# A change to a kernel

A Trainium2 kernel in raw Bass. Each change is traced through the code before it is run; then its result is given, and at the end why.

## The inputs

From the reference program:

~~~python
kernel_name = 'mk_gnn_preln_d4_gnn_r64_623f81'
~~~

The reference program's inputs, by name, type and shape:

~~~text
x: float32 [100000, 64]
src: int32 [25000]
dst: int32 [25000]
edge_attr_32: float32 [25000, 32]
edge_weight: float32 [25000]
edge_weight1: float32 [25000, 1]
L0_gnn_W3: float32 [128, 64]
L0_gnn_b3: float32 [128]
L0_gnn_W4: float32 [64, 128]
L0_gnn_b4: float32 [64]
L1_gnn_t: float32 [1]
L2_gnn_u: float32 [16, 1]
L2_gnn_W1: float32 [97, 128]
L2_gnn_b1: float32 [128]
L2_gnn_W2: float32 [128, 64]
L2_gnn_b2: float32 [64]
L3_gnn_W: float32 [64, 128]
L3_gnn_b: float32 [64]
~~~

## The kernel

This version passes the check below. Parts that the changes do not touch are left out, as marked.

~~~python
import concourse.bass as bass
from concourse import mybir
from contextlib import ExitStack
N, C, E = 100000, 64, 25000
HID = 128
ATTR = 32
P = 125
T = E // P
U = 4
CE = U * P
CHUNKS = T // U
PAIRS = CHUNKS // 2
ND = N // P
# ... lines 14 to 19 left out
TW = C + 1
LISTS = 6
LIST_U = {k: 4 if k < 4 else 2 if k < 6 else 1 for k in range(2, LISTS + 1)}
U2 = max(LIST_U.values())
NR = P * 209
# ... lines 25 to 30 stand in the diff
        term.append(term[-1] * k)
    term.reverse()
    c = [1]
# ... lines 34 to 41 left out
    def __init__(self, eng, sem, base=0):
        self.eng, self.sem, self.base, self.n = eng, sem, base, 0
# ... lines 44 to 51 left out
def gnn(nc, x, src_pad, dst_pad, attr, w, w3t, b3, w4t, b4, t_in, u_in, w1, b1, w2, b2, wl3, bl3, ratios, out):
# ... lines 53 to 69 left out
    with ctx:
# ... lines 71 to 73 left out
            def sem(name):
                used.append(nc.alloc_semaphore(name))
                return used[-1]
# ... lines 77 to 83 left out
        sb = lambda name, shape, dt=f32: ctx.enter_context(nc.sbuf_tensor(name, shape, dt))
        two = [ctx.enter_context(nc.psum_tensor(f"banks{i}", [128, 2, 512], f32)) for i in range(4)]
        bank = [two[i // 2][:, i % 2, :] for i in range(8)]
        pool_went_on, pe_went_on = (ctx.enter_context(nc.semaphore(n)) for n in ("pool_went_on", "pe_went_on"))
        ident = sb("ident", [128, 128])
# ... lines 89 to 98 left out
        khl = sb("khl", [P, T, 3])
        place = sb("place", [P, ND])
        pos_f = sb("pos_f", [P, T])
# ... lines 102 to 108 stand in the diff
        b3_sb, b1_sb, b1u, bl3_sb = sb("b3_sb", [HID, 1]), sb("b1_sb", [HID, 1]), sb("b1u", [HID, 1]), sb("bl3_sb", [C, 1])
        b4B, b2B, c0B = sb("b4B", [P, C]), sb("b2B", [P, C]), sb("c0B", [P, C])
        rat = sb("rat", [P, TERMS + 1])
        tB, uB, scale = sb("tB", [P, 1]), sb("uB", [HID, 1]), sb("scale", [P, 1])
        eps = sb("eps", [P, 1])
        one = sb("one", [P, 1])
# ... lines 115 to 119 left out
        def brd(a, n, f=C):
            return a.unsqueeze(2).to_broadcast([P, n, f])
        def rows(a, n):
            return a.unsqueeze(1).to_broadcast([P, n, a.shape[-1]])
        def exists(n, m, k):
            return not isinstance(m, int) or 0 <= 2 * m + k < n
# ... lines 126 to 134 left out
        def ln_centre(dve, link, X, s, xc, n):
            link(dve.tensor_reduce(out=s, in_=X, axis=AX.X, op=ALU.add))
            return dve.scalar_tensor_tensor(out=xc, in0=brd(s, n), scalar=-1.0 / C, in1=X, op0=ALU.mult, op1=ALU.add)
        def ln_square(act, xc, sq):
            return act.activation(sq, xc, ACT.Square)
        def ln_var(dve, sq, v):
            return dve.tensor_reduce(out=v, in_=sq, axis=AX.X, op=ALU.add)
        def ln_std(act, v, sd):
            return act.activation(sd, v, ACT.Sqrt, bias=eps[:, :], scale=1.0 / C)
        def ln_relu(dve, link, sd, rs, xc, h, n):
            link(dve.reciprocal(rs, sd))
            return dve.scalar_tensor_tensor(out=h, in0=xc, scalar=0.0, in1=brd(rs, n), op0=ALU.max, op1=ALU.mult)
        def fwd(pe, ps, X, f, last_sem):
            pe.sem_inc(pe_went_on, 1)
# ... lines 149 to 154 stand in the diff
                ins = pe.transpose(ps[0:P, u * f:(u + 1) * f], S[0:f, u * P:(u + 1) * P], ident[0:f, 0:f])
            ins.then_inc(last_sem, 1)
        r3 = lambda a, n=U: a[:, :].rearrange("p (u f) -> p u f", u=n)
        def prows(ps, f=C):
            return ps[0:P, 0:U * f].rearrange("p (u f) -> p u f", f=f)
        with ExitStack() as st:
# ... lines 161 to 187 left out
            with nc.Block() as block:
                @block.sync
                def _(sp):
                    col = lambda a: a.rearrange("(n o) -> n o", o=1)
                    for dst_sb, a in (
# ... lines 193 to 199 stand in the diff
                            (b3_sb[:, :], col(b3)), (b1_sb[:, :], col(b1)), (bl3_sb[:, :], col(bl3)),
                            (b4B[:, :], b4.partition_broadcast(P)), (b2B[:, :], b2.partition_broadcast(P)),
                            (rat[:, :], ratios.partition_broadcast(P)), (tB[:, :], t_in.partition_broadcast(P)),
                            (uB[:, :], u_in[0, :].partition_broadcast(HID))):
# ... lines 204 to 215 left out
                    sp.wait_ge(same_moved, 32)
                    sp.wait_ge(filled, 16 * (4 + len(lists)))
# ... lines 218 to 224 stand in the diff
                    pool.memset(none[:, :], 0.0).then_inc(none_begun, 1)
                    pool.wait_ge(none_begun, 1)
# ... lines 227 to 229 left out
                    pool.memset(ident[:, :], 0.0).then_inc(built, 1)
# ... lines 231 to 250 left out
                def _(pe):
                    pe.wait_ge(head_ready, 1)
                    pe.matmul(bank[4][0:P, 0:C], h0[:, :], w2_sb[:, :], start=True, stop=True).then_inc(c0_mm, 1)
# ... lines 254 to 275 left out
                def _(dve):
# ... lines 277 to 285 left out
                    dve.wait_ge(loaded, NLOAD)
# ... lines 287 to 297 left out
                    dve.tensor_scalar(h0[:, :], b1u[:, 0:1].to_broadcast([HID, P]), 0.0, None, ALU.max).then_inc(head_ready, 1)
# ... lines 299 to 357 left out
            with ExitStack() as s2:
                sb, sem, sems = alloc(s2)
                GC = 2 * U
                GN = ND // GC
                UW = T // GN
                ixd, ixs = ([sb(f"{n}{b}", [P, UW], i32) for b in range(2)] for n in ("ixd", "ixs"))
                gvd, gvs = ([sb(f"{n}{b}", [P, UW * NW]) for b in range(2)] for n in ("gvd", "gvs"))
                sentinel = sb("sentinel", [1, 2])
                got, begun, pads, rlink = sems("got"), sem("begun"), sem("pads"), sem("index_link")
                words_link, xoc_r = sem("words_link"), sem("xoc_r")
                XB, Q, XO, XOC, H2, O = ([sb(f"dn_{n}{b}", [P, GC * C]) for b in range(2)] for n in ("xb", "q", "x1", "x1c", "h2", "o"))
                HX = [sb(f"dn_hx{b}", [P, GC, 2 * C]) for b in range(2)]
# ... lines 370 to 376 stand in the diff
                xb_r, q_r, x1_r, o_r, dl = sem("xb_r"), sem("q_r"), sem("x1_r"), sem("o_r"), [sem(f"dense_link{i}") for i in range(4)]
                rG = lambda a: r3(a, GC)
                node_cols = lambda a, g: a.rearrange("(p c) f -> p c f", p=P)[:, bass.ds(g * GC, GC), :]
                with nc.Block() as block:
                    @block.gpsimd
                    def _(pool):
                        pool.memset(sentinel[:, :], -1.0).then_inc(begun, 1)
                        def turn(m, k):
                            g = 2 * m + k
                            a = (k + 1) % 2
                            if exists(GN, m, k + 1):
# ... lines 388 to 390 left out
                                pool.sem_inc(pool_went_on, 1)
                                pool.tensor_tensor(out=rG(XB[a]), in0=X[a], in1=rows(b4B[:, :], GC), op=ALU.add).then_inc(xb_r, 1)
                            if exists(GN, m, k - 1):
# ... lines 394 to 396 left out
                                pool.sem_inc(pool_went_on, 1)
                                pool.tensor_tensor(out=rG(XOC[a]), in0=rG(XO[a]), in1=rows(c0B[:, :], GC), op=ALU.add).then_inc(xoc_r, 1)
                                cols = bass.ds((g - 1) * UW, UW)
                                pool.wait_ge(got[a], (m + (k - 1) // 2) * (32 * UW) + 32 * UW)
                                pool.sem_inc(pool_went_on, 1)
# ... lines 402 to 405 left out
                            if exists(GN, m, k + 1):
                                cols = bass.ds((g + 1) * UW, UW)
                                pool.sem_inc(pool_went_on, 1)
                                pool.tensor_copy(ixs[a][:, :], src_i[:, cols])
                                Chain(pool, rlink, g + 1).link(pool.tensor_copy(ixd[a][:, :], dst_i[:, cols]))
                                pool.sem_inc(pool_went_on, 1)
# ... lines 412 to 416 left out
                        pipeline(pool, turn, GN, 1, 1)
                    @block.sync
                    def _(sp):
# ... lines 420 to 423 left out
                        sp.dma_start(X[0], node_cols(x, 0)).then_inc(x_in[0], 16)
                        def turn(m, k):
                            g = 2 * m + k
                            b, q, a = k % 2, m + k // 2, (k - 1) % 2
                            if exists(GN, m, k - 1):
                                sp.wait_ge(q_r, g)
                                sp.dma_start(node_cols(qs, g - 1), rG(Q[a])).then_inc(q_stored[a], 16)
                            if exists(GN, m, k):
                                sp.wait_ge(h_r, g + 1)
                                sp.dma_start(node_cols(hx, g), HX[b][:, :, :]).then_inc(hx_stored[b], 16)
                            if exists(GN, m, k - 2):
                                sp.wait_ge(o_r, g - 1)
                                sp.dma_start(node_cols(h1, g - 2), rG(H2[b])).then_inc(h_stored[b], 16)
                                sp.dma_start(node_cols(out, g - 2), rG(O[b])).then_inc(o_stored[b], 16)
                            if exists(GN, m, k + 2):
                                if exists(GN, m, k):
                                    sp.wait_ge(hx_stored[b], q * 16 + 16)
                                    sp.wait_ge(hT_mm, g * 2 + 2)
                                    sp.wait_ge(xb_r, g + 1)
                                sp.dma_start(X[b], node_cols(x, g + 2)).then_inc(x_in[b], 16)
                        pipeline(sp, turn, GN, 2, 2, first=-1)
                        for stored in (q_stored, hx_stored, h_stored, o_stored):
                            for b in range(2):
                                sp.wait_ge(stored[b], 16 * (GN // 2))
                    @block.vector
                    def _(dve):
                        def turn(m, k):
                            g = 2 * m + k
                            b, a = k % 2, (k + 1) % 2
                            if exists(GN, m, k):
                                dve.wait_ge(squared[0], g + 1)
                                ln_var(dve, rG(SQ[0]), v_[0][:, :]).then_inc(var_r[0], 1)
                            if exists(GN, m, k - 2):
                                dve.wait_ge(squared[1], g - 1)
                                ln_var(dve, rG(SQ[1]), v_[1][:, :]).then_inc(var_r[1], 1)
                            if exists(GN, m, k):
                                ch = Chain(dve, dl[0], g * 2)
                                dve.wait_ge(std_r[0], g + 1)
                                ch.link(dve.reciprocal(rs_[0][:, :], sd_[0][:, :]))
                                ch.link(dve.tensor_tensor(out=rs_[0][:, :], in0=rs_[0][:, :], in1=words[:, bass.ds(g * GC, GC), 1], op=ALU.mult))
                                dve.scalar_tensor_tensor(out=H1[b], in0=rG(XC[0]), scalar=0.0, in1=brd(rs_[0][:, :], GC),
                                                         op0=ALU.max, op1=ALU.mult).then_inc(h_r, 1)
                            if exists(GN, m, k - 2):
                                ch = Chain(dve, dl[1], (g - 2) * 2)
                                dve.wait_ge(std_r[1], g - 1)
                                if exists(GN, m, k - 4):
                                    dve.wait_ge(h_stored[b], (m + (k - 4) // 2) * 16 + 16)
                                    dve.wait_ge(o_stored[b], (m + (k - 4) // 2) * 16 + 16)
                                ch.link(ln_relu(dve, ch.link, sd_[1][:, :], rs_[1][:, :], rG(XC[1]), rG(H2[b]), GC))
                                dve.wait_ge(xoc_r, g - 1)
                                dve.tensor_tensor(out=O[b][:, :], in0=H2[b][:, :], in1=XOC[b][:, :], op=ALU.add).then_inc(o_r, 1)
                            if exists(GN, m, k - 1):
                                dve.wait_ge(q_r, g)
                                dve.wait_ge(xb_r, g)
                                if exists(GN, m, k - 3):
                                    dve.wait_ge(xoc_r, g - 2)
                                dve.tensor_tensor(out=XO[a][:, :], in0=XB[a][:, :], in1=Q[a][:, :], op=ALU.add).then_inc(x1_r, 1)
# ... lines 481 to 494 left out
                        pipeline(dve, turn, GN, 1, 2)
                    @block.scalar
                    def _(act):
                        def turn(m, k):
                            if exists(GN, m, k):
                                act.wait_ge(var_r[0], 2 * m + k + 1)
                                ln_std(act, v_[0][:, :], sd_[0][:, :]).then_inc(std_r[0], 1)
                            if exists(GN, m, k - 2):
                                act.wait_ge(var_r[1], 2 * m + k - 1)
                                ln_std(act, v_[1][:, :], sd_[1][:, :]).then_inc(std_r[1], 1)
                            if exists(GN, m, k - 1):
                                b = (k - 1) % 2
                                act.wait_ge(q_mm, 2 * m + k)
                                if exists(GN, m, k - 3):
                                    act.wait_ge(q_stored[b], (m + (k - 3) // 2) * 16 + 16)
                                act.activation(Q[b][:, :], bank[4][0:P, 0:GC * C], ACT.Copy).then_inc(q_r, 1)
# ... lines 511 to 517 stand in the diff
                            if exists(GN, m, k):
                                for h in range(2):
                                    act.wait_ge(z_mm, (2 * m + k) * 2 + h + 1)
                                    act.activation(Z[h][:, :], bank[2 + h][0:HID, 0:CE], ACT.Relu, bias=b3_sb[:, :]).then_inc(z_r, 1)
                            if exists(GN, m, k - 1):
                                act.wait_ge(centred[1], 2 * m + k)
                                ln_square(act, XC[1][:, :], SQ[1][:, :]).then_inc(squared[1], 1)
                        pipeline(act, turn, GN, 1, 2)
                    @block.tensor
                    def _(pe):
                        def turn(m, k):
                            if not exists(GN, m, k):
# ... lines 530 to 546 stand in the diff
                                        in_offset=bass.IndirectOffsetOnAxis(ap=ix[:, u:u + 1], axis=0)).then_inc(sem_, 16)
        def scatter(pool, table, ix, rows_sb, f, sem_, limit=N):
            for u in range(U):
# ... lines 550 to 552 left out
        def list_count(dve, link, n, fits, pairs_f, count, tiles):
# ... lines 554 to 556 left out
            link(dve.tensor_reduce(out=pairs_f, in_=fits, axis=AX.X, op=ALU.add))
# ... lines 558 to 567 left out
        class Sort:
# ... lines 569 to 586 left out
            def one_hots(self, dve, m, k, i):
# ... lines 588 to 605 left out
                dve.sem_inc(self.src_free[i], 1)
# ... lines 607 to 617 left out
            def begin(self, pe):
                if self.first:
                    pe.sem_inc(self.place_added, 1)
# ... lines 621 to 636 left out
            def copy_places(self, act, c, i):
                act.wait_ge(self.place_added, c * 2 + i + 1)
                act.activation(place[:, :].rearrange("p (a c) -> p a c", a=2), self.run[0:P, :, 0:HALF], ACT.Copy)\
# ... lines 640 to 642 left out
        with ExitStack() as st:
            sb, sem, sems = alloc(st)
            XD, QSD = sb("x_dst", [P, T, C]), sb("qs_dst", [P, T, C])
# ... lines 646 to 652 stand in the diff
                    "ix_ready", "ixe_ready", "gathered", "mT", "scanned", "sums_back", "sum", "x_kept", "agg", "aT_mm", "aT", "z_mm", "z", "q_mm", "q", "q_kept", "sent"))
                m1 = sem("c1_zero")
                sort = Sort((sb, sem, sems), 0)
                col_bank, row_bank = bank[0], bank[1]
                with nc.Block() as block:
                    @block.gpsimd
                    def _(pool):
                        def gathers(m, k):
# ... lines 661 to 666 left out
                            pool.sem_inc(pool_went_on, 1)
                            gather(pool, GS[b], C, hx.rearrange("n (a f) -> (n a) f", a=2), ixs[b], got[b])
                            gather(pool, GD[b], 2 * C, hx, ixd[b], got[b])
                        def scatters(m, k):
                            b, q = k % 2, m + k // 2
                            pool.wait_ge(q_r[b], q + 1)
                            pool.wait_ge(ixe_r[b], q + 1)
                            pool.sem_inc(pool_went_on, 1)
# ... lines 675 to 682 left out
                    def _(dve):
# ... lines 684 to 687 left out
                        def turn(m, k):
# ... lines 689 to 701 left out
                            dve.tensor_tensor_scan(S[b][:, :], mask_d[0:C, bass.ds((2 * m + k) * CE, CE)], col_bank[0:C, 0:CE],
                                                   S[1 - b][:, CE - 1:CE], ALU.mult, ALU.add).then_inc(s_r[b], 1)
# ... lines 704 to 707 left out
                            dve.tensor_tensor(out=r3(A[b]), in0=own_rows[:, :, 0:C], in1=prows(row_bank), op=ALU.add).then_inc(sum_r[b], 1)
                            dve.wait_ge(sum_r[b], q + 1)
                            dve.tensor_tensor(out=r3(A[b]), in0=r3(A[b]), in1=dinv, op=ALU.mult).then_inc(a_r[b], 1)
# ... lines 711 to 716 left out
                            dve.tensor_tensor(out=r3(QO[b]), in0=prows(row_bank), in1=dinv, op=ALU.mult).then_inc(q_r[b], 1)
                        pipeline(dve, turn, CHUNKS, 1, 1)
                    @block.scalar
                    def _(act):
                        def indices(c, i):
                            act.activation(ixs[i][:, :], src_i[:, bass.ds(c * U, U)], ACT.Copy, scale=2.0)
                            act.activation(ixd[i][:, :], dst_i[:, bass.ds(c * U, U)], ACT.Copy).then_inc(ix_r[i], 1)
                        def pair(j):
                            for b in range(2):
                                c = j * 2 + b
                                sort.copy_places(act, c, 0)
                                act.wait_ge(got[b], j * (32 * U) + 32 * U)
# ... lines 729 to 735 stand in the diff
                                act.wait_ge(sent[b], j * (16 * U))
                                act.activation(ixe[b][:, :], dst_end[:, bass.ds(c * U, U)], ACT.Copy).then_inc(ixe_r[b], 1)
                                act.wait_ge(q_r[b], j + 1)
                                act.activation(QSD[:, bass.ds(c * U, U), :], r3(QO[b]), ACT.Copy).then_inc(q_kept[b], 1)
# ... lines 740 to 745 left out
                    def _(pe):
                        sort.begin(pe)
                        def turn(m, k):
                            b, q = k % 2, m + k // 2
                            if exists(CHUNKS, m, k):
                                sort.select(pe, 2 * m + k, 0)
                                pe.wait_ge(s_r[b], q + 1)
                                if exists(CHUNKS, m, k - 1):
# ... lines 754 to 765 stand in the diff
                                pe.wait_ge(got[a], qa * (32 * U) + 32 * U)
                                fwd(pe, col_bank, r3(GS[a]), C, mT[a])
# ... lines 768 to 770 left out
            with ExitStack() as s2:
                sb, sem, sems = alloc(s2)
                G, Y, XC, SQ, H, O = ([sb(f"c2_{n}{b}", [P, U * C]) for b in range(2)] for n in ("g", "y", "xc", "sq", "h", "o"))
                s_, v_, sd_, rs_ = ([sb(f"c2_{n}{b}", [P, U]) for b in range(2)] for n in ("sum", "var", "std", "rstd"))
                S = [sb(f"c2_s{b}", [C, CE]) for b in range(2)]
# ... lines 776 to 780 left out
                with nc.Block() as block:
                    @block.gpsimd
                    def _(pool):
                        def gathers(m, k):
# ... lines 785 to 788 left out
                            pool.sem_inc(pool_went_on, 1)
                            gather(pool, G[b], C, qs, ixs[b], got[b])
                        def scatters(m, k):
# ... lines 792 to 794 left out
                            pool.sem_inc(pool_went_on, 1)
# ... lines 796 to 804 left out
                    def _(dve):
# ... lines 806 to 810 left out
                        def turn(m, k):
# ... lines 812 to 823 left out
                            dve.tensor_tensor_scan(S[b][:, :], mask_d[0:C, bass.ds((2 * m + k) * CE, CE)], bank[0][0:C, 0:CE],
                                                   S[1 - b][:, CE - 1:CE], ALU.mult, ALU.add).then_inc(s_r[b], 1)
# ... lines 826 to 831 left out
                            ln_centre(dve, ch.link, r3(Y[b]), s_[b][:, :], r3(XC[b]), U).then_inc(centred[b], 1)
# ... lines 833 to 914 left out
        with ExitStack() as st:
# ... lines 916 to 928 left out
            with nc.Block() as block:
# ... lines 930 to 985 left out
                def _(pe):
# ... lines 987 to 991 left out
                    for i in range(2):
                        ins = pe.transpose(bank[3 + i][0:P, 0:T // 2], end_row[:, i * P:(i + 1) * P], ident[0:T // 2, 0:T // 2])
# ... lines 994 to 998 left out
                def _(pool):
                    with pool.Fori(0, PAIRS) as j:
                        for b in range(2):
                            pool.wait_ge(lr_r[b], j + 1)
                            pool.sem_inc(pool_went_on, 1)
# ... lines 1004 to 1009 stand in the diff
            wk = sb("wk", [P, T])
            with ExitStack() as s2:
                sb, sem, sems = alloc(s2)
                G, M = ([sb(f"t1_{n}{b}", [P, U * C]) for b in range(2)] for n in ("g", "m"))
                TR = [sb(f"t1_tr{b}", [P, U * TW]) for b in range(2)]
                S = [sb(f"t1_s{b}", [C, CE]) for b in range(2)]
# ... lines 1016 to 1019 left out
                with nc.Block() as block:
                    @block.gpsimd
                    def _(pool):
                        with pool.Fori(0, PAIRS) as j:
                            for b in range(2):
                                pool.wait_ge(ix_r[b], j + 1)
                                pool.wait_ge(m_r[b], j)
                                pool.sem_inc(pool_went_on, 1)
                                gather(pool, G[b], C, h1, ixs[b], got[b])
                    @block.vector
                    def _(dve):
# ... lines 1031 to 1037 left out
                        def turn(m, k):
# ... lines 1039 to 1045 left out
                            if exists(CHUNKS, m, k):
# ... lines 1047 to 1052 left out
                                dve.tensor_tensor_scan(S[b][:, :], mask_s[0:C, bass.ds((2 * m + k) * CE, CE)], bank[4 * b][0:C, 0:CE],
                                                       S[1 - b][:, CE - 1:CE], ALU.mult, ALU.add).then_inc(s_r[b], 1)
                        pipeline(dve, turn, CHUNKS, 1, 0)
                    @block.scalar
                    def _(act):
                        def indices(c, i):
                            act.activation(ixs[i][:, :], dstS_i[:, bass.ds(c * U, U)], ACT.Copy).then_inc(ix_r[i], 1)
                        def pair(j):
                            for b in range(2):
# ... lines 1062 to 1067 left out
                                act.activation(r3(TR[b])[:, :, 0:C], prows(bank[4 * b + 1]), ACT.Copy).then_inc(row_r[b], 1)
                                act.activation(DEL[:, bass.ds(c * U, U), :], prows(bank[4 * b + 1]), ACT.Copy).then_inc(d_r[b], 1)
# ... lines 1070 to 1098 left out
            for k in range(2, LISTS + 1):
                UL, CL = LIST_U[k], LIST_U[k] * P
                with ExitStack() as s2:
# ... lines 1102 to 1107 left out
                    G, M, TR = tl("g", [P, UL * TW]), tl("m", [P, UL * TW]), tl("tr", [P, UL * TW])
                    gix, tix, lix = tl("gix", [P, UL], i32), tl("tix", [P, UL], i32), tl("lix", [P, UL], i32)
                    cont, endf, wr, actv, wa, tf, lf, ps3 = (tl(n, [P, UL]) for n in ("cont", "endf", "wr", "actv", "wa", "tf", "lf", "ps3"))
                    MKT, S = tl("maskT", [TW, CL]), tl("s", [TW, CL])
# ... lines 1112 to 1115 left out
                    dl, z_r = sem(nm + "link"), sem(nm + "zero")
# ... lines 1117 to 1119 left out
                    with nc.Block() as block:
# ... lines 1121 to 1129 left out
                        def _(pool):
                            with pool.Fori(0, pairs_of(pool)) as j:
# ... lines 1132 to 1138 left out
                                for b in range(2):
# ... lines 1140 to 1148 left out
                                    for u in range(UL):
                                        at = bass.IndirectOffsetOnAxis(ap=tix[b][:, u:u + 1], axis=0)
# ... lines 1151 to 1236 left out
            with nc.If(left > P):
                for first, STEPS in ((2, TERMS // 2), (2 + TERMS // 2, TERMS // 2 - 1)):
                    with ExitStack() as s2:
                        sb, sem, sems = alloc(s2)
                        G, TR = ([sb(f"tk{first}_{n}{b}", [P, U * TW]) for b in range(2)] for n in ("g", "tr"))
                        M = [sb(f"tk{first}_m{b}", [P, U * C]) for b in range(2)]
                        S = [sb(f"tk{first}_s{b}", [C, CE]) for b in range(2)]
# ... lines 1244 to 1357 left out
            with nc.Else():
                with ExitStack() as s2:
# ... lines 1360 to 1363 left out
                    G, G0, X, ACC, DL = sb("tl_g", [P, TW]), sb("tl_g0", [P, C]), sb("tl_x", [P, C]), sb("tl_acc", [P, C]), sb("tl_dl", [P, C])
# ... lines 1365 to 1368 left out
                    with nc.Block() as block:
# ... lines 1370 to 1383 left out
                        def _(pe):
                            pe.wait_ge(rows_in, 32)
                            pe.transpose(bank[0][0:P, 0:P], R[:, 1:2].to_broadcast([P, P]), ident[0:P, 0:P])
                            pe.transpose(bank[1][0:P, 0:P], R[:, 0:1].to_broadcast([P, P]), ident[0:P, 0:P]).then_inc(keys_T, 1)
                            with pe.Fori(0, TERMS - LISTS - 1) as i:
                                pe.wait_ge(x_r, i + 1)
                                pe.matmul(bank[2][0:P, 0:C], MT[:, :], X[:, :], start=True, stop=True).then_inc(g_mm, 1)
# ... lines 1391 to 1393 left out
                        def _(dve):
# ... lines 1395 to 1409 left out
                            dve.tensor_scalar(X[:, :], G0[:, :], ratios_py[LISTS + 1], None, ALU.mult).then_inc(x_r, 1)
                            dve.wait_ge(x_r, 1)
                            link(dve.tensor_copy(ACC[:, :], X[:, :]))
                            before = ch.n
                            with dve.Fori(0, TERMS - LISTS - 1) as i:
                                ch = Chain(dve, dl, i * 1 + before)
                                dve.wait_ge(g_mm, i + 1)
                                dve.tensor_scalar(X[:, :], bank[2][0:P, 0:C], rat[:, bass.ds(i + LISTS + 2, 1)], None, ALU.mult).then_inc(x_r, 1)
                                dve.wait_ge(x_r, i + 2)
                                ch.link(dve.tensor_tensor(out=ACC[:, :], in0=ACC[:, :], in1=X[:, :], op=ALU.add))
# ... lines 1420 to 1425 stand in the diff
                ixs, ixe = ([sb(f"l2_{n}{b}", [P, U], i32) for b in range(2)] for n in ("ixs", "ixe"))
                AR = [sb(f"l2_attr{b}", [P, U * (1 + 2 * ATTR)]) for b in range(2)]
                IN = [sb(f"l2_in{b}", [3 * ATTR, CE]) for b in range(2)]
                AS, AM, MEAN = ([t[i * ATTR:(i + 1) * ATTR, :] for t in IN] for i in range(3))
                big_all = [sb(f"l2_big{b}", [2 * ATTR, CE]) for b in range(2)]
                BM = [t[ATTR:2 * ATTR, :] for t in big_all]
                Z = [sb(f"l2_z{b}", [HID, CE]) for b in range(2)]
                swap = sb("l2_swap", [P, C])
                ix_r, ixe_r, got, a_in, a_T, sum_r, sc_r, mean_r, z_mm, z_r, l2_mm, o_r, sent = (sems(f"l2_{n}") for n in (
                    "ix_ready", "ixe_ready", "gathered", "attr_in", "attr_T", "sums", "scanned", "mean", "z_mm", "z", "rows_mm", "rows", "sent"))
# ... lines 1436 to 1438 left out
                with nc.Block() as block:
                    @block.gpsimd
                    def _(pool):
                        def gathers(m, k):
# ... lines 1443 to 1446 left out
                            pool.sem_inc(pool_went_on, 1)
                            gather(pool, G[b], C, out, ixs[b], got[b])
                        def scatters(m, k):
# ... lines 1450 to 1452 left out
                            pool.sem_inc(pool_went_on, 1)
# ... lines 1454 to 1467 left out
                    def _(dve):
# ... lines 1469 to 1474 left out
                        def turn(m, k):
                            if exists(CHUNKS, m, k):
# ... lines 1477 to 1483 left out
                                if exists(CHUNKS, m, k - 2):
                                    dve.wait_ge(z_mm[b], q)
# ... lines 1486 to 1491 left out
                                dve.tensor_tensor(out=MEAN[b], in0=AS[b], in1=bank[4 * b + 3][0:ATTR, 0:CE], op=ALU.mult).then_inc(mean_r[b], 1)
# ... lines 1493 to 1510 left out
                    def _(act):
                        def indices(c, i):
                            act.activation(ixs[i][:, :], srcS_i[:, bass.ds(c * U, U)], ACT.Copy).then_inc(ix_r[i], 1)
                        def pair(j):
                            for b in range(2):
# ... lines 1516 to 1519 left out
                                act.wait_ge(z_mm[b], j + 1)
                                act.wait_ge(l2_mm[b], j)
                                act.activation(Z[b][:, :], bank[4 * b + 1][0:HID, 0:CE], ACT.Relu, bias=b1u[:, :]).then_inc(z_r[b], 1)
                                act.wait_ge(sent[b], j * (16 * U))
                                act.activation(ixe[b][:, :], srcS_end[:, bass.ds(c * U, U)], ACT.Copy).then_inc(ixe_r[b], 1)
# ... lines 1525 to 1530 left out
                    def _(pe):
                        def turn(m, k):
                            if exists(CHUNKS, m, k + 1):
# ... lines 1534 to 1537 left out
                                pe.sem_inc(pe_went_on, 1)
                                for u in range(U):
                                    at = slice(u * P, (u + 1) * P)
                                    pe.transpose(bank[4 * b][0:2 * ATTR, at], r3(AR[b])[:, u, 1:1 + 2 * ATTR], ident[0:P, 0:P])
                                    ins = pe.transpose(bank[4 * b + 3][0:ATTR, at], r3(AR[b])[:, u, 0:1].to_broadcast([P, ATTR]), ident[0:P, 0:P])
                                ins.then_inc(a_T[b], 1)
                            if exists(CHUNKS, m, k):
                                b, q = k % 2, m + k // 2
                                pe.wait_ge(mean_r[b], q + 1)
                                pe.matmul(bank[4 * b + 1][0:HID, 0:CE], w1_sb[:, :], IN[b][:, :], start=True, stop=True).then_inc(z_mm[b], 1)
                                pe.wait_ge(z_r[b], q + 1)
                                if exists(CHUNKS, m, k - 2):
                                    pe.wait_ge(o_r[b], q)
                                for u in range(U):
# ... lines 1552 to 1557 stand in the diff
            with ExitStack() as s2:
                sb, sem, sems = alloc(s2)
                G, XC, SQ, H = ([sb(f"l3_{n}{b}", [P, 2 * U * C]) for b in range(2)] for n in ("g", "xc", "sq", "h"))
                s_, v_, sd_, rs_ = ([sb(f"l3_{n}{b}", [P, 2 * U]) for b in range(2)] for n in ("sum", "var", "std", "rstd"))
                ixs, ixd = ([sb(f"l3_{n}{b}", [P, U], i32) for b in range(2)] for n in ("ixs", "ixd"))
                HT = [[sb(f"l3_hT{k}{b}", [C, CE]) for b in range(2)] for k in range(2)]
                MX, BM, XT, R = ([sb(f"l3_{n}{b}", [C, CE]) for b in range(2)] for n in ("max", "big", "uv", "r"))
                ix_r, got, centred, squared, var_r, std_r, h_r, hT_mm, hT_r, uv_mm, big_r, mx_r, sum_r, r_r, r_back, res_r, kept = (sems(f"l3_{n}") for n in (
                    "ix_ready", "gathered", "centred", "squared", "var", "std", "h", "hT_mm", "hT", "uv_mm", "big", "max", "sum", "relu", "back", "res", "kept"))
                dl, m1 = sem("l3_link"), sem("l3_zero")
                rU = lambda a: r3(a, 2 * U)
                with nc.Block() as block:
                    @block.gpsimd
                    def _(pool):
                        with pool.Fori(0, PAIRS) as j:
                            for b in range(2):
# ... lines 1574 to 1576 left out
                                pool.sem_inc(pool_went_on, 1)
# ... lines 1578 to 1580 left out
                    def _(dve):
# ... lines 1582 to 1586 left out
                        def turn(m, k):
# ... lines 1588 to 1606 left out
                            if ahead:
# ... lines 1608 to 1610 left out
                                if exists(CHUNKS, m, k - 1):
                                    dve.wait_ge(hT_mm[a], qa)
                                ln_relu(dve, ch.link, sd_[a][:, :], rs_[a][:, :], rU(XC[a]), rU(H[a]), 2 * U).then_inc(h_r[a], 1)
                                assert ch.n == K, ch.n
                            if now:
# ... lines 1616 to 1624 left out
                                dve.tensor_tensor(out=XT[b][:, :], in0=MX[b][:, :], in1=bank[4 * b + 3][0:C, 0:CE], op=ALU.add).then_inc(sum_r[b], 1)
# ... lines 1626 to 1685 left out
            with ExitStack() as s2:
                sb, sem, sems = alloc(s2)
                O = [sb(f"fin_o{b}", [P, U * C]) for b in range(2)]
# ... lines 1689 to 1715 left out
def kernel(x, src, dst, edge_attr_32, edge_weight, edge_weight1, L0_gnn_W3, L0_gnn_b3, L0_gnn_W4, L0_gnn_b4, L1_gnn_t,
# ... lines 1717 to 1722 left out
    given = dict(x=x, src_pad=pad(src), dst_pad=pad(dst), edge_attr_32=edge_attr_32, edge_weight=edge_weight,
                 w3t=np.asarray(L0_gnn_W3).T, b3=L0_gnn_b3, w4t=np.asarray(L0_gnn_W4).T, b4=L0_gnn_b4, t=L1_gnn_t,
# ... lines 1725 to 1736 left out
~~~

## The check

Each version is built for the chip and then run in the instruction-level simulator with its race detector on. The run must end, and the outputs must be finite and agree with the reference within bounds. A version can fail by a data race, a semaphore race, a deadlock, NaN or inf, wrong values, a read of memory that it has not written, or a refusal by the build. The simulator fills memory that was never written with NaN and refuses most reads of bytes that still belong to an earlier tile.

## Change 1, to the kernel above

~~~diff
--- before.py
+++ after.py
@@ -25,6 +25,7 @@
 NOWHERE = E + 2
 NW = 3
 BIG = 3.0e38
+STOP = 0
 def taylor_ratios():
     term = [1]
     for k in range(M_TERMS, 0, -1):
@@ -102,7 +103,7 @@
         iota_lo, iota_hi = sb("iota_lo", [P, ND], f16), sb("iota_hi", [P, P], f16)
         tri_lt = sb("tri_lt", [P, P])
         node0 = sb("node0", [P, 1])
-        w3_sb, w4_sb = sb("w3_sb", [C, HID]), sb("w4_sb", [HID, C])
+        w3_sb, w4_sb = sb("w3_sb", [2 * C, HID]), sb("w4_sb", [HID, C])
         w1_sb, w1u = sb("w1_sb", [3 * ATTR, HID]), sb("w1u", [HID, 1])
         w2_sb = sb("w2_sb", [HID, C])
         wl3_sb, wu_sb = sb("wl3_sb", [C, 2, C]), sb("wu_sb", [C, C])
@@ -149,6 +150,19 @@
             for u in range(U):
                 ins = pe.transpose(ps[0:f, u * P:(u + 1) * P], X[:, u, 0:f], ident[0:P, 0:P])
             ins.then_inc(last_sem, 1)
+        def fwd_pairs(pe, ps, X, last_sem):
+            pe.sem_inc(pe_went_on, 1)
+            for i in range(U // 2):
+                ins = pe.transpose(ps[0:2 * C, i * P:(i + 1) * P], X[:, 2 * i:2 * i + 2, :], ident[0:P, 0:P])
+            ins.then_inc(last_sem, 1)
+        def w3_products(pe, ps, HT, last_sem):
+            for odd in range(2):
+                ins = pe.matmul(ps[0:HID, odd * (CE // 2):(odd + 1) * (CE // 2)], w3_sb[odd * C:(odd + 1) * C, :],
+                                HT[odd * C:(odd + 1) * C, :], start=True, stop=True)
+            ins.then_inc(last_sem, 1)
+        def tile_at(u):
+            at = (u % 2) * (CE // 2) + u // 2 * P
+            return slice(at, at + P)
         def back(pe, ps, S, f, last_sem):
             pe.sem_inc(pe_went_on, 1)
             for u in range(U):
@@ -193,7 +207,7 @@
                             (src_i[:, :], tile_major(src_pad[1:E + 1])), (dst_i[:, :], tile_major(dst_pad[1:E + 1])),
                             (dnx_i[:, :], tile_major(dst_pad[2:E + 2])),
                             (dst_row[:, :], tile_rows(dst_pad[1:E + 1])), (dst_row0[:, :], tile_rows(dst_pad[0:E])), (head[:, :, 4:5], w.rearrange("(t p o) -> p t o", p=P, o=1)),
-                            (w3_sb[:, :], w3t), (w4_sb[:, :], w4t), (w2_sb[:, :], w2),
+                            (w3_sb[0:C, :], w3t), (w3_sb[C:2 * C, :], w3t), (w4_sb[:, :], w4t), (w2_sb[:, :], w2),
                             (w1_sb[:, :], w1[0:3 * ATTR, :]),
                             (w1u[:, :], w1[3 * ATTR:3 * ATTR + 1, :].rearrange("o h -> h o")),
                             (wl3_sb[:, :, :], wl3.rearrange("(s c) o -> c s o", s=2)),
@@ -218,7 +232,7 @@
                     sp.wait_ge(tabs_ready, 2)
                     sp.dma_start(node_words.rearrange("(p c) o -> p c o", p=P), words[:, :, :]).then_inc(stored, 16)
                     sp.wait_ge(stored, 16)
-                NLOAD = 16 * 20
+                NLOAD = 16 * 21
                 @block.gpsimd
                 def _(pool):
                     pool.memset(zeros[:, :], 0.0).then_inc(empty_ready, 1)
@@ -370,7 +384,7 @@
                 H1, X = [t[:, :, 0:C] for t in HX], [t[:, :, C:2 * C] for t in HX]
                 XC, SQ = [sb(f"dn_xc{i}", [P, GC * C]) for i in range(2)], [sb(f"dn_sq{i}", [P, GC * C]) for i in range(2)]
                 s_, v_, sd_, rs_ = ([sb(f"dn_{n}{i}", [P, GC]) for i in range(2)] for n in ("sum", "var", "std", "rstd"))
-                HT, Z = [sb(f"dn_hT{h}", [C, CE]) for h in range(2)], [sb(f"dn_z{h}", [HID, CE]) for h in range(2)]
+                HT, Z = [sb(f"dn_hT{h}", [2 * C, CE // 2]) for h in range(2)], [sb(f"dn_z{h}", [HID, CE]) for h in range(2)]
                 x_in, q_stored, hx_stored, h_stored, o_stored = (sems(n) for n in ("x_in", "q_stored", "hx_stored", "h_stored", "o_stored"))
                 centred, squared, var_r, std_r, h_r = sems("centred"), sems("squared"), sems("var_r"), sems("std_r"), sem("h_r")
                 hT_mm, hT_r, z_mm, z_r, q_mm = sem("hT_mm"), sem("hT_r"), sem("z_mm"), sem("z_r"), sem("q_mm")
@@ -511,7 +525,7 @@
                             if exists(GN, m, k):
                                 for h in range(2):
                                     act.wait_ge(hT_mm, (2 * m + k) * 2 + h + 1)
-                                    act.activation(HT[h][:, :], bank[h][0:C, 0:CE], ACT.Copy).then_inc(hT_r, 1)
+                                    act.activation(HT[h][:, :], bank[h][0:2 * C, 0:CE // 2], ACT.Copy).then_inc(hT_r, 1)
                             if exists(GN, m, k + 1):
                                 act.wait_ge(centred[0], 2 * m + k + 2)
                                 ln_square(act, XC[0][:, :], SQ[0][:, :]).then_inc(squared[0], 1)
@@ -530,17 +544,19 @@
                                 return
                             pe.wait_ge(h_r, 2 * m + k + 1)
                             for h in range(2):
-                                fwd(pe, bank[h], H1[k % 2][:, h * U:(h + 1) * U, :], C, hT_mm)
+                                fwd_pairs(pe, bank[h], H1[k % 2][:, h * U:(h + 1) * U, :], hT_mm)
                             for h in range(2):
                                 pe.wait_ge(hT_r, (2 * m + k) * 2 + h + 1)
-                                pe.matmul(bank[2 + h][0:HID, 0:CE], w3_sb[:, :], HT[h][:, :], start=True, stop=True).then_inc(z_mm, 1)
+                                w3_products(pe, bank[2 + h], HT[h], z_mm)
                             for h in range(2):
                                 pe.wait_ge(z_r, (2 * m + k) * 2 + h + 1)
                                 for u in range(U):
-                                    ins = pe.matmul(bank[4][0:P, (h * U + u) * C:(h * U + u + 1) * C], Z[h][:, u * P:(u + 1) * P], w4_sb[:, :],
+                                    ins = pe.matmul(bank[4][0:P, (h * U + u) * C:(h * U + u + 1) * C], Z[h][:, tile_at(u)], w4_sb[:, :],
                                                     start=True, stop=True)
                             ins.then_inc(q_mm, 1)
                         pipeline(pe, turn, GN, 0, 0)
+        if STOP == 1:
+            return
         def gather(pool, rows_sb, f, table, ix, sem_):
             for u in range(U):
                 pool.indirect_dma_start(out=rows_sb[:, u * f:(u + 1) * f], out_offset=None, in_=table,
@@ -646,7 +662,7 @@
             with ExitStack() as s2:
                 sb, sem, sems = alloc(s2)
                 GS, GD = [sb(f"c1_gs{b}", [P, U * C]) for b in range(2)], [sb(f"c1_gd{b}", [P, U * 2 * C]) for b in range(2)]
-                S, AT, Z = [sb(f"c1_s{b}", [C, CE]) for b in range(2)], [sb(f"c1_aT{b}", [C, CE]) for b in range(2)], [sb(f"c1_z{b}", [HID, CE]) for b in range(2)]
+                S, AT, Z = [sb(f"c1_s{b}", [C, CE]) for b in range(2)], [sb(f"c1_aT{b}", [2 * C, CE // 2]) for b in range(2)], [sb(f"c1_z{b}", [HID, CE]) for b in range(2)]
                 A, QO = [sb(f"c1_a{b}", [P, U * C]) for b in range(2)], [sb(f"c1_q{b}", [P, U * C]) for b in range(2)]
                 ixs, ixd, ixe = ([sb(f"c1_{n}{b}", [P, U], i32) for b in range(2)] for n in ("ixs", "ixd", "ixe"))
                 ix_r, ixe_r, got, mT, s_r, s_back, sum_r, x_kept, a_r, aT_mm, aT_r, z_mm, z_r, q_mm, q_r, q_kept, sent = (sems(f"c1_{n}") for n in (
@@ -729,7 +745,7 @@
                                 if not isinstance(j, int):
                                     indices(c + 2, b)
                                 act.wait_ge(aT_mm[b], j + 1)
-                                act.activation(AT[b][:, :], col_bank[0:C, 0:CE], ACT.Copy).then_inc(aT_r[b], 1)
+                                act.activation(AT[b][:, :], col_bank[0:2 * C, 0:CE // 2], ACT.Copy).then_inc(aT_r[b], 1)
                                 act.wait_ge(z_mm[b], j + 1)
                                 act.activation(Z[b][:, :], row_bank[0:HID, 0:CE], ACT.Relu, bias=b3_sb[:, :]).then_inc(z_r[b], 1)
                                 sort.copy_places(act, c, 1)
@@ -754,12 +770,12 @@
                                     pe.wait_ge(q_r[1 - b], m + (k + 1) // 2)
                                 back(pe, row_bank, S[b], C, s_back[b])
                                 pe.wait_ge(a_r[b], q + 1)
-                                fwd(pe, col_bank, r3(A[b]), C, aT_mm[b])
+                                fwd_pairs(pe, col_bank, r3(A[b]), aT_mm[b])
                                 pe.wait_ge(aT_r[b], q + 1)
-                                pe.matmul(row_bank[0:HID, 0:CE], w3_sb[:, :], AT[b][:, :], start=True, stop=True).then_inc(z_mm[b], 1)
+                                w3_products(pe, row_bank, AT[b], z_mm[b])
                                 pe.wait_ge(z_r[b], q + 1)
                                 for u in range(U):
-                                    ins = pe.matmul(row_bank[0:P, u * C:(u + 1) * C], Z[b][:, u * P:(u + 1) * P], w4_sb[:, :], start=True, stop=True)
+                                    ins = pe.matmul(row_bank[0:P, u * C:(u + 1) * C], Z[b][:, tile_at(u)], w4_sb[:, :], start=True, stop=True)
                                 ins.then_inc(q_mm[b], 1)
                             if exists(CHUNKS, m, k + 1):
                                 a, qa = (k + 1) % 2, m + (k + 1) // 2
@@ -1004,6 +1020,8 @@
                             scatter(pool, lists[2], ixl_t[b], lrec[b], 4, lr_sent[b], E + 1)
                     for b in range(2):
                         pool.wait_ge(lr_sent[b], 16 * U * PAIRS)
+        if STOP == 3:
+            return
         with ExitStack() as st:
             sb, sem, sems = alloc(st)
             DEL = sb("series", [P, T, C])
@@ -1420,6 +1438,8 @@
                             dve.sem_inc(x_r, 1)
                             dve.wait_ge(sums_mm, 1)
                             dve.tensor_copy(DL[:, :], bank[3][0:P, 0:C]).then_inc(dl_r, 1)
+            if STOP == 4:
+                return
             with ExitStack() as s2:
                 sb, sem, sems = alloc(s2)
                 G, H, O, D = ([sb(f"l2_{n}{b}", [P, U * C]) for b in range(2)] for n in ("g", "h", "o", "series"))
@@ -1552,6 +1572,8 @@
                                     ins = pe.matmul(bank[4 * b + 2][0:P, u * C:(u + 1) * C], Z[b][:, u * P:(u + 1) * P], w2_sb[:, :], start=True, stop=True)
                                 ins.then_inc(l2_mm[b], 1)
                         pipeline(pe, turn, CHUNKS, 1, 0)
+        if STOP == 5:
+            return
         with ExitStack() as st:
             sb, sem, sems = alloc(st)
             RES = sb("res", [P, T, C])
~~~

### Trace

1. Hunks in order.
   - `STOP = 0` is added.
   - `w3_sb` grows from [64, 128] to [128, 128].
   - Three helpers appear: `fwd_pairs`, `w3_products`, `tile_at`.
   - `w3t` is loaded twice, into partitions 0:64 and 64:128, and `NLOAD` goes from 16 * 20 to 16 * 21.
   - The dense `HT` becomes [128, 250], and its evacuation reads `bank[h][0:128, 0:250]`.
   - The dense PE turn uses `fwd_pairs`, `w3_products` and `Z[h][:, tile_at(u)]` on banks 0 to 4, with `hT_mm`, `z_mm` and `q_mm`.
   - The first convolution's `AT` becomes [128, 250], with the same edits on `col_bank` and `row_bank`.
   - Four `if STOP == n: return` lines are added, for n = 1, 3, 4 and 5.

2. Early returns. `STOP` is 0, and none of the tests against 1, 3, 4 or 5 is true. No stage is cut off, so these lines change nothing that is built.

3. Loads. Does anything read `w3_sb[64:128, :]` before it is written? The load tuple now holds `(w3_sb[0:C, :], w3t), (w3_sb[C:2 * C, :], w3t)`, one entry where there was one, plus one. The count rises by one transfer, 16, and `NLOAD` becomes 336. The printed `dve.wait_ge(loaded, NLOAD)` precedes the vector work that yields `head_ready`, and a later block holds the dense PE work. Both copies are [64, 128], so the shapes agree. The loop body that issues the transfers is left out.

4. Space. `w3_sb` still takes 128 * 4 = 512 bytes per partition. Each `HT` and `AT` falls from 2000 to 1000 bytes per partition. No growth arises.

5. Pair transposes. For the first dense half, `X = H1[0][:, 0:4, :]`.
   - i = 0 takes `X[:, 0:2, :]`, 125 partitions by 2 * 64 elements, with a step of 128 elements between the two tiles because `H1` is `t[:, :, 0:C]`.
   - The output is `ps[0:128, 0:125]`. For i = 1 it is `ps[0:128, 125:250]`, from tiles 2 and 3.
   - The contraction is 125 against `ident[0:125, 0:125]`; 128 output partitions and 250 columns (1000 bytes) fit a bank.
   - Partitions come from dim 0 and later dims step inside the row, so the operand form fits the rule for engines. Whether the builder's transpose accepts a three-dimensional input is not visible; its mapping is plain.
   - Partitions 0:64 hold tiles 0 and 2; partitions 64:128 hold tiles 1 and 3.

6. Evacuation. `act.wait_ge(hT_mm, (2 * m + k) * 2 + h + 1)` waits for 1 and 2 on the first turn. `fwd_pairs` increments once, on its last transpose, so the increments stay 1 per half. The Copy reads 128 x 250, exactly what was written. For the first convolution, `aT_mm[b]` reaches j + 1 likewise, and `AT[b][:, :]` is fully written.

7. Column order. `w3_products` with odd = 0 writes `ps[0:128, 0:250]` from tiles 0 and 2. With odd = 1 it writes `ps[0:128, 250:500]` from tiles 1 and 3. `tile_at` gives 0:125, 250:375, 125:250 and 375:500 for u = 0, 1, 2, 3. Tile u is therefore read from its own columns, and the Relu still reads `0:CE` = 0:500, all written. The output order into `bank[4]` and `row_bank` is unchanged, so the values agree when the writes land.

8. Written bits. Does the second `start=True` spoil the first product? It clears the bits over the whole bank in the written quadrants, but not data. The first product is a complete group with `stop=True` and nothing accumulates on it later. That question closes by the PSUM rule that only bits are cleared.

9. Array rows. The operands of the two products start at different partitions.
   - odd = 0: `w3_sb[0:64, :]` and `HT[0:64, :]`, so row groups 0 and 1.
   - odd = 1: `w3_sb[64:128, :]` and `HT[64:128, :]`, so row groups 2 and 3.
   - Both starts, 0 and 64, are legal, and the operands of each product match.
   - M is 128 for both, so all four quadrants of the output are written by both.

10. Are those two writes kept apart in time? For the first dense half both go to `bank[2]`: columns 0:250 and 250:500 of the same 2 KiB bank. Between them `for odd in range(2)` issues nothing: no wait, no drain. Only the last one increments `z_mm`. The Trainium skill's PSUM page states that different row tiles may not access one bank at once and that software must synchronise them; two such writes into one bank x quadrant raise PSUM_COLLISION, or give silently wrong sums when very narrow. Disjoint columns do not help, because the rule goes by bank x quadrant.

11. Does queue order close this? The skill's TensorE page says matmuls start and complete in program order, but also that those on different row groups run concurrently, with starts about 4 ns apart. With 250 columns each, the second streams while the first is still writing. Ordered starts and ends therefore leave the overlap in place.

12. Same pattern elsewhere. In the first convolution `w3_products(pe, row_bank, AT[b], z_mm[b])` puts both row tiles into `bank[1]`, columns 0:250 and 250:500, again with no wait between. It occurs for every chunk. In the earlier version this product was one matmul with K = 64 at row 0, so it had no second row tile.

13. Neighbouring banks. Dense h = 0, odd = 1 in `bank[2]` may overlap h = 1, odd = 0 in `bank[3]`; those are separate banks. The w4 products wait on `z_r`, which follows the Relu and hence `z_mm`. Because matmuls complete in order, the single increment on the last product covers both for that reader.

14. Cross-engine counts. `z_mm` gets one increment per `w3_products` call, as before, and `q_mm` is unchanged. The wait `sp.wait_ge(hT_mm, g * 2 + 2)` before X is reloaded still holds, since two increments occur per group. No deadlock or semaphore race shows.

15. Weighing. The data layout, load counts, shapes and semaphores are consistent. The exposed place is the pair of unsynchronised writes from row tiles 0:64 and 64:128 into `bank[2]`, met on the first dense turn and so before the convolution's. It does not hinge on another engine's pace. The forecast is a PSUM bank conflict, reported as a data race. The remaining doubt is whether the race detector models row tiles of one engine; if it does not, the values would come out right and the version would pass.

Verdict before the run: it fails with a data race (chance of passing: 38 in 100).

### Result

The version was refused by the build.

~~~text
AssertionError: matmul: the stationary operand (lhsT) lowers to [[1024, 125], [128, 2], [1, 64]], which must be a [K, M] pattern with exactly one free dimension (got 3 dims including the partition dim); slice or rearrange lhsT so its free dims merge (the compiler back end: "RHS AP can only have one free dimension")
  line 557, in _: pipeline(pe, turn, GN, 0, 0)
  line 132, in pipeline: turn(j + lo, 0)
  line 547, in turn: fwd_pairs(pe, bank[h], H1[k % 2][:, h * U:(h + 1) * U, :], hT_mm)
  line 156, in fwd_pairs: ins = pe.transpose(ps[0:2 * C, i * P:(i + 1) * P], X[:, 2 * i:2 * i + 2, :], ident[0:P, 0:P])
~~~

## Trying a fix

The build refuses the stationary operand of a transpose: [[1024, 125], [128, 2], [1, 64]] has two free dimensions where one is allowed. The trace ends at the dense call `fwd_pairs(pe, bank[h], ...)`. `HX` holds GC * 2 * C = 1024 elements per partition, and `H1` is `t[:, :, 0:C]`, so adjacent tiles lie 128 elements apart but are only 64 long. The slice `X[:, 2 * i:2 * i + 2, :]` cannot merge into one run. The change's dense call set this off. In the first convolution `r3(A[b])` is packed, so steps 64 and 1 merge into 128 contiguous elements, and that call can stay. The repair must give the dense half the same pair layout from one-tile operands: tile u goes to partitions (u % 2) * 64 onward and columns (u // 2) * 125 onward. Repacking `HX` would alter the joined rows stored to `hx`.

~~~diff
--- before.py
+++ after.py
@@ -545,5 +545,9 @@
                             pe.wait_ge(h_r, 2 * m + k + 1)
                             for h in range(2):
-                                fwd_pairs(pe, bank[h], H1[k % 2][:, h * U:(h + 1) * U, :], hT_mm)
+                                pe.sem_inc(pe_went_on, 1)
+                                for u in range(U):
+                                    ins = pe.transpose(bank[h][u % 2 * C:(u % 2 + 1) * C, u // 2 * P:(u // 2 + 1) * P],
+                                                       H1[k % 2][:, h * U + u, :], ident[0:P, 0:P])
+                                ins.then_inc(hT_mm, 1)
                             for h in range(2):
                                 pe.wait_ge(hT_r, (2 * m + k) * 2 + h + 1)
~~~

Each dense stationary operand is now 125 partitions by one run of 64. Four transposes fill `bank[h][0:128, 0:250]` exactly, with one increment per half, so counts and `tile_at` hold. New risk lies in outputs that start at partition 64, a second column tile. Column tiles may share a bank on disjoint partitions. The refusal could also have hidden the row-tile overlap of `w3_products` that step 10 found, and the convolution's pair operand has yet to be built. These doubts weigh almost as much as the cure. Chance of passing: 62 in 100.

The patched version was refused by the build.

~~~text
DOES NOT COMPILE: (Matmult: I-1216)Source Kernel "kernel:"File "kernel.py",line 549 [INTERNAL_ERROR] [NCC_IBIR151] PSUM partition on transpose matrix multiplication outputs must be 0, got partition 64 instead!
[cut]
~~~

### A second try, on top of the first

The first try cured the two-dimension refusal, but its patch fell short: its odd dense transposes write partitions 64:128, and the message, cut at its end, says that transpose outputs must start at partition 0, not 64. The line was `pe.transpose(bank[h][u % 2 * C:...])`, set off at u = 1. An ordinary matmul against `ident` gives the same X.T and may start at 64, its column tile. The convolution's pair transposes start at 0 and stay. A second exposure, which step 10 named, is mended too: the two products of `w3_products` come from row tiles 0 and 64 and write one bank, `bank[2 + h]` or `row_bank`. Queue order does not part row tiles, so the odd product must wait for the even one's completion, counted per call on its own semaphore.

~~~diff
--- before.py
+++ after.py
@@ -156,6 +156,9 @@
                 ins = pe.transpose(ps[0:2 * C, i * P:(i + 1) * P], X[:, 2 * i:2 * i + 2, :], ident[0:P, 0:P])
             ins.then_inc(last_sem, 1)
-        def w3_products(pe, ps, HT, last_sem):
+        def w3_products(pe, ps, HT, last_sem, even_sem, n):
             for odd in range(2):
+                if odd:
+                    ins.then_inc(even_sem, 1)
+                    pe.wait_ge(even_sem, n)
                 ins = pe.matmul(ps[0:HID, odd * (CE // 2):(odd + 1) * (CE // 2)], w3_sb[odd * C:(odd + 1) * C, :],
                                 HT[odd * C:(odd + 1) * C, :], start=True, stop=True)
@@ -389,4 +392,5 @@
                 centred, squared, var_r, std_r, h_r = sems("centred"), sems("squared"), sems("var_r"), sems("std_r"), sem("h_r")
                 hT_mm, hT_r, z_mm, z_r, q_mm = sem("hT_mm"), sem("hT_r"), sem("z_mm"), sem("z_r"), sem("q_mm")
+                w3_even = sem("w3_even")
                 xb_r, q_r, x1_r, o_r, dl = sem("xb_r"), sem("q_r"), sem("x1_r"), sem("o_r"), [sem(f"dense_link{i}") for i in range(4)]
                 rG = lambda a: r3(a, GC)
@@ -547,10 +551,10 @@
                                 pe.sem_inc(pe_went_on, 1)
                                 for u in range(U):
-                                    ins = pe.transpose(bank[h][u % 2 * C:(u % 2 + 1) * C, u // 2 * P:(u // 2 + 1) * P],
-                                                       H1[k % 2][:, h * U + u, :], ident[0:P, 0:P])
+                                    ins = pe.matmul(bank[h][u % 2 * C:(u % 2 + 1) * C, u // 2 * P:(u // 2 + 1) * P],
+                                                    H1[k % 2][:, h * U + u, :], ident[0:P, 0:P], start=True, stop=True)
                                 ins.then_inc(hT_mm, 1)
                             for h in range(2):
                                 pe.wait_ge(hT_r, (2 * m + k) * 2 + h + 1)
-                                w3_products(pe, bank[2 + h], HT[h], z_mm)
+                                w3_products(pe, bank[2 + h], HT[h], z_mm, w3_even, (2 * m + k) * 2 + h + 1)
                             for h in range(2):
                                 pe.wait_ge(z_r, (2 * m + k) * 2 + h + 1)
@@ -673,4 +677,5 @@
                     "ix_ready", "ixe_ready", "gathered", "mT", "scanned", "sums_back", "sum", "x_kept", "agg", "aT_mm", "aT", "z_mm", "z", "q_mm", "q", "q_kept", "sent"))
                 m1 = sem("c1_zero")
+                w3_even = sems("c1_w3_even")
                 sort = Sort((sb, sem, sems), 0)
                 col_bank, row_bank = bank[0], bank[1]
@@ -777,5 +782,5 @@
                                 fwd_pairs(pe, col_bank, r3(A[b]), aT_mm[b])
                                 pe.wait_ge(aT_r[b], q + 1)
-                                w3_products(pe, row_bank, AT[b], z_mm[b])
+                                w3_products(pe, row_bank, AT[b], z_mm[b], w3_even[b], q + 1)
                                 pe.wait_ge(z_r[b], q + 1)
                                 for u in range(U):
~~~

The identity products are no transposes, so the partition-0 rule should not touch them; each has one free dimension, and its output starts at its column tile, 0 or 64. Their `start=True` clears bits, not data. The even product's increment and the wait for n keep both row tiles apart, with counts 1, 2, 3 in the dense turns and q + 1 per convolution buffer. New risk: three more semaphores, a builder rule on column tiles with K = 125, rounding in an identity product, or a later refusal still hidden. Chance of passing: 68 in 100.

The patched version passed the check.

The patched version passed in the simulator; it was not run on a chip. The dense identity products cure the refusals for the check and give up the dense pair transposes. The added waits give up the overlap of the two row tiles; no run tested the products without them. The convolution's pair operand built unchanged. "Repacking `HX` would alter the joined rows" holds only while the store stays as printed: a rearranged store could keep them.

## Why change 1 failed

The rule comes from the build's message: a stationary operand has one free dimension after merging. Before the change, `fwd` passed `X[:, u, 0:f]`, one contiguous run per transpose, and wrote each output from partition 0, so it met this rule and the one that the first try ran into. That second rule did not bind the ordinary matmul here: the same product as an ordinary matmul against `ident` built with its output in the upper column tile. The exposure of step 10 has its own rule, from the skill's PSUM page: writes from different row tiles into one bank must be kept apart by software. One K = 64 matmul per product protected those lines before.

On a chip. The build refuses this version, so no program exists and nothing reaches a chip.

The trace in hindsight. Step 5 went wrong. It worked out "a step of 128 elements between the two tiles" and then closed with "the operand form fits the rule for engines" and "its mapping is plain". It did note that acceptance of a three-dimensional input "is not visible", but it set that doubt aside on the strength of a legal partition dimension and left the number of free dimensions of the stationary operand untested. The printed code gave the contrast in `fwd`, which passes one tile at a time. Step 15 repeated the error by calling the shapes consistent. It also named the race detector's model as the remaining doubt and said that the version would otherwise pass, so the doubt of step 5 was dropped from the forecast.

Steps 9 to 12 named another fault, two row tiles writing one PSUM bank. The build stopped before it could be tested, so it is not run; the skill's PSUM page supports it. The patched version does not have it: the odd product waits until the even one has completed, on `w3_even` in the dense stage and on `w3_even[b]` in the convolution. Its pass does not show whether the check would have reported the overlap.

To carry over. When a change widens a transpose or matmul input to several tiles at once, write out the stationary operand's steps and counts from the parent tile's row, and check that its free dimensions merge into one. A slice that takes a contiguous run of several elements, but not all, from each of several inner rows, such as 64 of 128 elements, does not merge. When a repair moves the output of a TensorE transpose, check its start partition too: for float32 transposes like those here the build wants 0.
